# A change to a kernel

A Trainium2 kernel in raw Bass. Each change is traced through the code before it is run; then its result is given, and at the end why.

## The kernel

This version passes the check below. Parts that the changes do not touch are left out, as marked.

~~~python
import concourse.bass as bass
from concourse import mybir
from contextlib import ExitStack
F32 = mybir.dt.float32
F32R = mybir.dt.float32r
BF16 = mybir.dt.bfloat16
I32 = mybir.dt.int32
ALU = mybir.AluOpType
ACT = mybir.ActivationFunctionType
AX = mybir.AxisListType
RMAX = bass.bass_isa.ReduceOp.max
P = 128
D = 512
KT = D // P
BATCH, SEQ = 2, 2048
TOK = BATCH * SEQ
BT = 512
NB = TOK // BT
# ... lines 19 to 27 left out
MAGIC = 1.5 * 2.0 ** 23
# ... lines 29 to 34 left out
for _n, _w in VEC_NAMES:
    VEC[_n] = (_at, _w)
    _at += _w
# ... lines 38 to 47 stand in the diff
    xT = ins["xT"].rearrange("(k p) t -> p k t", p=P)
    out_v = out.rearrange("b s c -> (b s) c").rearrange("(n p) c -> p n c", p=P)
    hs2_d = nc.dram_tensor("hs2_d", (D, TOK), F32, kind="Internal").ap().rearrange("(k p) t -> p k t", p=P)
    x1_d = nc.dram_tensor("x1_d", (TOK, D), F32, kind="Internal").ap().rearrange("(n p) c -> p n c", p=P)
    ctx = ExitStack()
    with ctx:
# ... lines 54 to 69 stand in the diff
    with eng.Fori(0, NB // 2 - 2) as i:
        body(2 * i + 1, 1, True, True)
        body(2 * i + 2, 0, True, True)
# ... lines 73 to 77 left out
def blocks(eng, first, body, last=None):
    first()
    body(0, 0, False, True)
    with eng.Fori(0, NB // 2 - 1) as i:
        body(2 * i + 1, 1, True, True)
        body(2 * i + 2, 0, True, True)
    body(NB - 1, 1, True, False)
    if last:
# ... lines 86 to 92 stand in the diff
            return mem.enter_context(nc.sbuf_tensor(name, shape, dt))
        def sem(name):
            sems.append(nc.alloc_semaphore(name))
            return sems[-1]
        with nc.sbuf_tensor("attn_stage", [P, 5, 2, KT, D], F32) as stage:
            raw = stage[:, :, 1]
# ... lines 99 to 103 left out
        hr = sb("h_parts", [P, 2, 2, KT, BT], F32R)
        hf = sb("h_full", [P, KT, BT])
        rstd = sb("rstd1", [P, BT])
        tr = sb("tanh_r", [P, BT])
        ti = sb("tanh_i", [P, 2, BT])
        a = sb("decay", [P, KT, BT])
        a2 = sb("decay_sq", [P, KT, BT])
# ... lines 111 to 117 stand in the diff
        carry = sb("carry", [P, KT, 1])
        small = sb("small", [P, 96])
        half_b = sb("half_b", [P, 2 * KT])
# ... lines 121 to 123 left out
        sty2 = small[:, 12:20].rearrange("p (k b) -> p k b", b=BATCH)
        dem = small[:, 20:28].rearrange("p (k b) -> p k b", b=BATCH)
        mhalf = small[:, 28:36]
# ... lines 127 to 133 stand in the diff
        s_sty_ps, s_dem_ps, s_dem_in, s_dem = sem("style_ps"), sem("demod_ps"), sem("demod_in"), sem("demod_done")
        s_dch, s_sp, s_tab, s_c4 = sem("setup_dve_chain"), sem("softplus_act"), sem("tab_done"), sem("decay_rate")
        s_abs, s_sty, s_sty2 = sem("alpha_abs"), sem("style_done"), sem("style_squared")
        names = ["cond_wT", "fc_wT", "fc_r_wT", "fc_i_wT", "fc_gate_wT"]
        parts = [cw] + [gw[:, n] for n in range(4)]
        w_loaded = [sem(f"w1_loaded{n}") for n in range(5)]
# ... lines 140 to 142 left out
        x_loaded, x_high, x_low = sem("x_loaded"), sem("x_high"), sem("x_low")
        y_ps, y_evac, y_clip, y_sq = sem("y_ps"), sem("y_evac"), sem("y_clipped"), sem("y_squared")
        cur_done = sem("cur_tab_done")
        sq_add, ms_ps, rms, rinv = sem("sq_added"), sem("mean_sq_ps"), sem("rms_done"), sem("rstd_done")
        h_full, h_high, h_low = sem("h_full_done"), sem("h_high"), sem("h_low")
        hs_ps, r_ps, i_ps, g_ps = sem("hs_ps"), sem("r_ps"), sem("i_ps"), sem("gate_ps")
        r_evac, i_evac, a_exp, a_min = sem("r_evac"), sem("i_evac"), sem("decay_exp"), sem("decay_min")
        i_one, a_sq, u_done, q_done = sem("i_plus_one"), sem("decay_squared"), sem("u_done"), sem("q_done")
        s_done, carry_s, scanned, g_evac = sem("s_done"), sem("carry_done"), sem("scanned"), sem("gate_evac")
        og_done, hs2_done, hs2_stored = sem("og_done"), sem("hs2_done"), sem("hs2_stored")
        C, HS, R, I = ps[0:2], ps[2:4], ps[4:6], ps[6:8]
        G = [R[0], I[0], R[1], I[1]]
# ... lines 155 to 172 stand in the diff
                sp.dma_start(vec[:], ins["vec"]).then_inc(s_vec, 16)
                sp.dma_start(condT, ins["condT"]).then_inc(s_cond, 16)
                sp.dma_start(aff, ins["affT"].rearrange("(k p) o -> p k o", p=P)).then_inc(s_aff, 16)
                load(0)
                load_weights(1)
                load(1)
                load_weights(2)
                load_weights(3)
                load_weights(4)
# ... lines 182 to 189 stand in the diff
                        if b == 0:
                            pe.wait_ge(w_low, k + 1)
                        pe.wait_ge(x_high, KT * b + k + 1)
                        pe.wait_ge(x_low, KT * b + k + 1)
# ... lines 194 to 196 left out
                i.then_inc(y_ps, 1)
            def project(b):
                pe.wait_ge(x_high, KT * (b + 1))
                pe.wait_ge(x_low, KT * (b + 1))
# ... lines 201 to 209 left out
            def mean_square(b, dst=C[0]):
                pe.wait_ge(sq_add, 3 * (b + 1))
                pe.matmul(dst[:], ones[:], hf[:, 0, :], start=True, stop=True).then_inc(ms_ps, 1)
            def product(q, bank, w, m, done, first=False):
# ... lines 214 to 221 left out
            def gates(b, q, m):
# ... lines 223 to 232 left out
                early = isinstance(b, int) and b == 0 and m == 0
# ... lines 234 to 240 left out
                if m >= 2:
                    pe.wait_ge(i_evac, KT * b + m - 1)
# ... lines 243 to 245 left out
            def body(b, q, nxt, nxt2):
                if nxt and not (isinstance(b, int) and b == 0):
                    project(b + 1)
                gates(b, q, 0)
# ... lines 250 to 255 stand in the diff
                for m in range(KT):
                    pe.wait_ge((r_evac, i_evac)[m % 2], KT * b + 3 + m // 2)
                    product(q, G[m], 3, m, g_ps)
            def prepare():
# ... lines 260 to 275 left out
                for m in range(KT):
                    if m < 2:
                        pe.wait_ge(y_evac, m + 1)
                    else:
                        pe.wait_ge(y_evac, KT + m - 1)
                    project_early(1, m)
# ... lines 282 to 289 stand in the diff
                act.wait_ge(y_ps, KT * b)
                for k in range(KT):
                    act.activation(xr[:, 0, k, :], xin[:, k, :], ACT.Copy,
                                   scale=cur[:, q, k:k + 1]).then_inc(x_high, 1)
            def y_tile(b, q, m):
                if not (isinstance(b, int) and b < 2):
                    act.wait_ge(hs2_done, KT * (b - 2) + m + 1)
                act.wait_ge(y_ps, KT * b + m + 1)
                act.activation(y[:, q, m, :], C[m % 2][:], ACT.Identity, scale=cur[:, q, KT + m:KT + m + 1],
                               bias=v("cond_bias", m)).then_inc(y_evac, 1)
            def squares(b, q):
                act.wait_ge(h_high, KT * b)
                act.wait_ge(h_low, KT * b)
                for m in range(KT):
                    act.wait_ge(y_clip, KT * b + m + 1)
                    act.activation(hf[:, m, :], y[:, q, m, :], ACT.Square).then_inc(y_sq, 1)
            def root(b):
                act.wait_ge(ms_ps, b + 1)
                act.wait_ge(h_full, KT * b)
                act.activation(rstd[:], C[0][:], ACT.Sqrt, bias=eps6).then_inc(rms, 1)
            def h_parts(b, q):
                if not (isinstance(b, int) and b < 2):
                    act.wait_ge(g_ps, KT * (b - 1))
                for k in range(KT):
                    act.wait_ge(h_full, KT * b + k + 1)
                    act.activation(hr[:, q, 0, k, :], hf[:, k, :], ACT.Copy).then_inc(h_high, 1)
            def decay(b, q, m):
# ... lines 317 to 322 left out
                act.activation(ti[:, m % 2, :], I[m % 2][:], ACT.Tanh, scale=0.5,
                               bias=half_b[:, KT + m:KT + m + 1]).then_inc(i_evac, 1)
                act.wait_ge(r_evac, KT * b + m + 1)
                act.wait_ge(scanned, KT * b)
                act.activation(a[:, m, :], tr[:], ACT.Exp, scale=c4[:, m:m + 1],
                               bias=c4[:, m:m + 1]).then_inc(a_exp, 1)
            def body(b, q, nxt, nxt2):
                if nxt:
# ... lines 331 to 336 left out
                    squares(b + 1, 1 - q)
                if nxt2:
                    x_parts(b + 2, q)
# ... lines 340 to 350 stand in the diff
                                   bias=quarter).then_inc(q_done, 1)
                for m in range(KT):
                    act.wait_ge(g_ps, KT * b + m + 1)
                    act.wait_ge(og_done, KT * b + max(m - 1, 0))
                    act.activation(gl[:, m % 2, :], G[m][:], ACT.Gelu, bias=v("gate_b", m)).then_inc(g_evac, 1)
            def split_high(n, ks=range(KT)):
                act.wait_ge(w_loaded[n], 16)
                for k in ks:
                    act.activation(parts[n][:, 0, k], raw[:, n, k], ACT.Copy, scale=w_scale(n, k)).then_inc(w_high, 1)
            def x_early(b):
                act.wait_ge(x_loaded, 16 * (b + 1))
# ... lines 362 to 364 left out
            def y_early(b, m):
                act.wait_ge(y_ps, KT * b + m + 1)
                act.activation(y[:, b, m, :], YB[b][m][:], ACT.Identity, scale=dem[:, m, 0:1],
                               bias=v("cond_bias", m)).then_inc(y_evac, 1)
# ... lines 369 to 371 left out
            def prepare():
# ... lines 373 to 397 left out
                act.wait_ge(ms_ps, 1)
                act.activation(rstd[:], MS0[:], ACT.Sqrt, bias=eps6).then_inc(rms, 1)
                y_early(1, 1)
                split_high(3)
                h_parts(0, 0)
# ... lines 403 to 408 stand in the diff
                for m in range(KT):
                    pool.wait_ge(a_min, KT * b + m + 1)
                    pool.wait_ge(s_done, KT * b)
                    pool.tensor_tensor(a2[:, m, :], a[:, m, :], a[:, m, :], ALU.mult).then_inc(a_sq, 1)
                for m in range(KT):
                    pool.wait_ge(og_done, KT * b + m + 1)
                    pool.tensor_tensor(u[:, m, :], u[:, m, :], y[:, q, m, :], ALU.add).then_inc(hs2_done, 1)
            def prepare():
# ... lines 417 to 424 stand in the diff
                    dve.scalar_tensor_tensor(out=XP[b][:, 1, k, :], in0=xin[:, k, :], scalar=sty[:, k, 0:1],
                                             in1=XP[b][:, 0, k, :].bitcast(F32), op0=ALU.mult,
                                             op1=ALU.subtract).then_inc(x_low, 1)
            def x_low_part(b, q):
                dve.wait_ge(y_evac, KT * (b - 1))
                dve.tensor_scalar(cur[:, q, :], tab[:, b, :], 1.0, None, ALU.mult).then_inc(cur_done, 1)
                for k in range(KT):
                    dve.wait_ge(x_high, KT * b + k + 1)
                    dve.scalar_tensor_tensor(out=xr[:, 1, k, :], in0=xin[:, k, :], scalar=cur[:, q, k:k + 1],
                                             in1=xr[:, 0, k, :].bitcast(F32), op0=ALU.mult,
                                             op1=ALU.subtract).then_inc(x_low, 1)
# ... lines 436 to 440 left out
            def add_squares(b):
                dve.wait_ge(y_sq, KT * (b + 1))
                dve.tensor_tensor(hf[:, 0, :], hf[:, 0, :], hf[:, 1, :], ALU.add).then_inc(sq_add, 1)
                dve.tensor_tensor(hf[:, 2, :], hf[:, 2, :], hf[:, 3, :], ALU.add).then_inc(sq_add, 1)
                dve.wait_ge(sq_add, 3 * b + 2)
                dve.tensor_tensor(hf[:, 0, :], hf[:, 0, :], hf[:, 2, :], ALU.add).then_inc(sq_add, 1)
            def normalise(b, q):
                dve.wait_ge(rms, b + 1)
                dve.reciprocal(rstd[:], rstd[:]).then_inc(rinv, 1)
                dve.wait_ge(rinv, b + 1)
                for k in range(KT):
                    dve.tensor_tensor(hf[:, k, :], y[:, q, k, :], rstd[:], ALU.mult).then_inc(h_full, 1)
                for k in range(KT):
                    dve.wait_ge(h_high, KT * b + k + 1)
                    dve.tensor_tensor(hr[:, q, 1, k, :], hf[:, k, :], hr[:, q, 0, k, :].bitcast(F32),
                                      ALU.subtract).then_inc(h_low, 1)
# ... lines 457 to 467 left out
            def body(b, q, nxt, nxt2):
                if nxt:
# ... lines 470 to 473 left out
                    add_squares(b + 1)
                if nxt2:
                    x_low_part(b + 2, q)
# ... lines 477 to 484 stand in the diff
                for m in range(KT):
                    dve.wait_ge(q_done, KT * b + m + 1)
                    dve.wait_ge(u_done, KT * b + m + 1)
                    dve.tensor_tensor(u[:, m, :], u[:, m, :], a2[:, m, :], ALU.mult).then_inc(s_done, 1)
                for m in range(KT):
# ... lines 490 to 492 left out
                    dve.wait_ge(og_done, KT * b)
                    dve.tensor_tensor_scan(so[:, m, :], a[:, m, :], u[:, m, :], carry[:, m, :],
                                           ALU.mult, ALU.add).then_inc(scanned, 1)
# ... lines 496 to 499 left out
            def split_low(n, ks=range(KT)):
                for k in ks:
                    dve.wait_ge(w_high, KT * n + k + 1)
                    if n == 0:
                        dve.wait_ge(s_wsq, k + 1)
                    dve.scalar_tensor_tensor(out=parts[n][:, 1, k], in0=raw[:, n, k], scalar=w_scale(n, k),
                                             in1=parts[n][:, 0, k].bitcast(F32), op0=ALU.mult,
                                             op1=ALU.subtract).then_inc(w_low, 1)
            def prepare():
                done = [0]
# ... lines 510 to 553 left out
                clip(1, 1, [0])
                normalise(0, 0)
                split_low(3)
# ... lines 557 to 579 stand in the diff
        for w, name, where in ((gw[n], "mlp_gate_wT", (G0, G1, G2)[n]), (fw[n], "mlp_fc_wT", (F0, F1, F2)[n])):
            chunks.append((ins[name].rearrange("(k p) o -> p k o", p=P)[:, :, cols],
                           at(f"raw_{name}{n}", [P, KT, D], where + HALF)[:], w[:, 0], w[:, 1], True))
        chunks.append((ins["out_wT"].rearrange("(k p) o -> p k o", p=P)[:, ks],
                       at(f"raw_out{n}", [P, KT, D], (O0, O1, O2)[n] + HALF)[:], ow[n][:, 0], ow[n][:, 1], False))
    NEXT = 3
    w_loaded = [sem(f"w2_loaded{n}") for n in range(len(chunks))]
    w_high, w_low = sem("w2_high"), sem("w2_low")
    z_loaded = (sem("hs2_loaded0"), sem("hs2_loaded1"))
    sq_done, sq_add, ms_ps, rms, rinv = (sem("hs2_squared"), sem("sq2_added"), sem("mean_sq2_ps"),
                                         sem("rms2_done"), sem("rstd2_done"))
    h_full, h_high, h_low = sem("h2_full_done"), sem("h2_high"), sem("h2_low")
# ... lines 592 to 599 stand in the diff
    T = [G[0], G[1], G[0], FB[0]]
    last_of = {"gate": g_ps, "fc": f_ps, "out": o_ps, "tokens": t_ps, "x1": r1, "hs2": r2, "stored": x_stored,
               "product": p_full, "gelu": g_evac, "h_full": h_full, "h_high": h_high, "h_low": h_low, "mean": ms_ps}
    LAST = FT * (NB - 1)
    cleared = sem("attention_cleared")
    attention_sems = sorted(x.num for x in sems)
    assert attention_sems == list(range(attention_sems[0], attention_sems[-1] + 1))
# ... lines 607 to 617 stand in the diff
            sp.dma_start(xt[:], x_nat[:, bass.ds(TT * b, TT), :]).then_inc(x_loaded, 16)
            if prev and nxt:
# ... lines 620 to 648 stand in the diff
        def product(b, bank, w, j, done):
            if j % KT == 0:
                wait_weights(b, 3 * (j // KT) + w)
            for k in range(KT):
                if j == 0 and w == 0:
                    pe.wait_ge(h_high, KT * b + k + 1)
                    pe.wait_ge(h_low, KT * b + k + 1)
# ... lines 656 to 658 left out
            i.then_inc(done, 1)
        def project_out(b, prev, j):
            if j % KT == 0:
                wait_weights(b, 3 * (j // KT) + 2)
            pe.wait_ge(p_high, FT * b + j + 1)
# ... lines 664 to 669 stand in the diff
                                  start=j == 0 and n == 0, stop=j == FT - 1 and n == 2)
            i.then_inc(o_ps, 1)
        def to_tokens(b, q, t):
            if t == 0:
                pe.wait_ge(zb_done, KT * (b + 1))
            if t < 2:
                pe.wait_ge(g_evac, FT * b + t + 5)
            elif t == 2:
                pe.wait_ge(g_evac, FT * b + FT - 1)
# ... lines 679 to 685 stand in the diff
                if prev and j == 0:
                    pe.wait_ge(r2, TT * b)
                if j >= 2:
                    pe.wait_ge(g_evac, FT * b + j - 1)
                if j - 2 in T_AT:
                    pe.wait_ge(r2, TT * b + T_AT[j - 2] + 1)
# ... lines 692 to 696 left out
                if nxt and j == MS:
                    pe.wait_ge(rms, b + 2)
                if not nxt:
                    ready(j)
# ... lines 701 to 712 stand in the diff
                if not nxt:
                    ready(FT)
                to_tokens(b, q, t)
# ... lines 716 to 730 stand in the diff
            for k in range(KT):
                act.activation(high[:, k], raw[:, k], ACT.Copy, scale=v("norm2_w", k) if scaled else 1.0)\
                   .then_inc(w_high, 1)
        def squares(b, q):
            act.wait_ge(z_loaded[q], 16 * half_count(b))
            if not (isinstance(b, int) and b == 0):
# ... lines 737 to 748 stand in the diff
            for k in range(KT):
                act.wait_ge(h_full, KT * b + k + 1)
                act.activation(hr[:, 0, k, :], hf[:, k, :], ACT.Copy).then_inc(h_high, 1)
        def body(b, q, prev, nxt):
            for j in range(FT):
                act.wait_ge(g_ps, FT * b + j + 1)
                if prev or j:
                    act.wait_ge(p_full, FT * b + j)
                act.activation(gg[:], G[j % 2][:], ACT.Gelu, bias=v("mlp_gate_b", j)).then_inc(g_evac, 1)
                act.wait_ge(p_full, FT * b + j + 1)
                if prev or j > 1:
                    act.wait_ge(o_ps, FT * b + max(j - 1, 0))
                act.activation(pr[:, j % 2, 0, :], pf[:], ACT.Copy).then_inc(p_high, 1)
                if not prev and NEXT + j < len(chunks):
                    split_high(NEXT + j)
                if nxt and j == SQ:
                    squares(b + 1, 1 - q)
# ... lines 766 to 802 stand in the diff
                dve.wait_ge(w_high, KT * n + k + 1)
                dve.scalar_tensor_tensor(out=low[:, k], in0=raw[:, k], scalar=v("norm2_w", k) if scaled else 1.0,
                                         in1=high[:, k].bitcast(F32), op0=ALU.mult, op1=ALU.subtract)\
                   .then_inc(w_low, 1)
        def add_squares(b):
            dve.wait_ge(sq_done, KT * (b + 1))
            dve.tensor_tensor(hf[:, 0, :], hf[:, 0, :], hf[:, 1, :], ALU.add).then_inc(sq_add, 1)
            dve.tensor_tensor(hf[:, 2, :], hf[:, 2, :], hf[:, 3, :], ALU.add).then_inc(sq_add, 1)
            dve.wait_ge(sq_add, 3 * b + 2)
            dve.tensor_tensor(hf[:, 0, :], hf[:, 0, :], hf[:, 2, :], ALU.add).then_inc(sq_add, 1)
        def normalise(b, q):
            dve.wait_ge(rms, b + 1)
# ... lines 815 to 823 stand in the diff
                dve.tensor_tensor(hr[:, 1, k, :], hf[:, k, :], hr[:, 0, k, :].bitcast(F32),
                                  ALU.subtract).then_inc(h_low, 1)
        def add_hs2(b, t):
            if t == 0:
                dve.wait_ge(x_loaded, 16 * (b + 1))
            dve.wait_ge(t_ps, TT * b + t + 1)
            dve.tensor_tensor(xt[:, t, :], T[t][:], xt[:, t, :], ALU.add).then_inc(r2, 1)
        def body(b, q, prev, nxt):
            for j in range(FT):
                dve.wait_ge(g_evac, FT * b + j + 1)
# ... lines 834 to 836 left out
                dve.scalar_tensor_tensor(out=pf[:], in0=FB[j % 2][:], scalar=v("mlp_fc_b", j), in1=gg[:],
                                         op0=ALU.add, op1=ALU.mult).then_inc(p_full, 1)
# ... lines 839 to 843 left out
                if nxt and j == SQ + 1:
                    add_squares(b + 1)
                if nxt and j == MS - 1:
                    normalise(b + 1, 1 - q)
# ... lines 848 to 854 stand in the diff
                h_low_part(b + 1)
            else:
                fronts()
            dve.wait_ge(o_ps, FT * (b + 1))
# ... lines 859 to 883 stand in the diff
    w1 = [at(f"int_w1_{n}", [P, 2, KT, D], w, F32R) for n, w in enumerate(W1_AT)]
    w2 = at("int_w2", [P, 2, KT, D], O2, F32R)
    tables = at("gain_tables", [P, 3, D], HR_AT, F32R)
# ... lines 887 to 917 left out
    hidin = small("cond_hidden_in", [P, 3, KT, BATCH])
    c_st = small("cond_stats", [P, 8])
    c_mv = small("cond_mean_var", [P, 4])
# ... lines 921 to 927 stand in the diff
    c_rows = [at(f"cond_rows{n}", [P, D], O0 + 2 * KB * n) for n in range(3)]
    hid_rows = at("cond_hidden_rows", [P, D], O0 + 6 * KB)
    part_rows = at("cond_part_rows", [P, D], O0 + 8 * KB)
# ... lines 931 to 935 left out
    raw = {0: at("raw_w1_0", [P, KT, D], G0 + HALF), 1: at("raw_w1_1", [P, KT, D], F0 + HALF),
# ... lines 937 to 941 left out
    t_hi = at("table_high", [P, 4, D], F2 + 6 * KB, F32R)
    zero_t = at("zero_row", [P, D], F2 + 14 * KB)
    rraw = ut
# ... lines 945 to 951 stand in the diff
             "amax_done", "scale_done", "inv_done", "q_mul", "q_clip", "q_cast", "added", "x_st", "x_ag", "x_ve",
             "x_rs", "xh_done", "h_gain", "h_bias", "h_st", "h_ag", "h_ve", "h_rs", "hn_done", "ids_set", "x_fence", "h_fence", "u_fence", "g_fence"]
# ... lines 954 to 956 left out
    stored = [sem(f"f_stored{t}") for t in range(TT)]
    LASTJ = FT * (NB - 1)
    ld = {n: sem("p_" + n) for n in ("small", "rows", "c_rows", "tables", "w2", "rhs", "mw1", "mw2")
# ... lines 960 to 973 left out
    setup, SETUP = sem("p_setup"), {"states": 1, "half": 2, "sum": 3, "ident": 4}
# ... lines 975 to 982 left out
    fronts = {"x": ["tx"], "h": ["th", "gh"], "t": ["tt", "gt"], "s": ["gs"]}
# ... lines 984 to 1023 left out
    def bank(kind, k):
        return next(bank_of[n] for n, it in enumerate(items) if it[0] == kind and it[1] == k)
    def sync_program(sp, mlp):
        def load(b):
            sp.dma_start(x1t[:], x1_d[:, bass.ds(TT * b, TT), :]).then_inc(S["x1_loaded"], 16)
# ... lines 1029 to 1047 left out
        def body(b, q, prev, nxt):
# ... lines 1049 to 1056 left out
        def early():
            sp.wait_ge(cleared, 1)
            sp.wait_ge(mlp["h_full"], KT * NB)
            sp.wait_ge(mlp["mean"], NB)
            for name, dst in (("aw", aw[:]), ("rowid", rowid[:]), ("id_pw", id_all[:])):
                sp.dma_start(dst, ins[name]).then_inc(ld["small"], 16)
            sp.wait_ge(setup, SETUP["states"])
            sp.dma_start(sT[:, :, 0:BATCH], ins["states"].rearrange("p (k b) -> p k b", b=BATCH))\
              .then_inc(ld["mw1"], 16)
            sp.wait_ge(mlp["tokens"], TT * (NB - 1))
            load(0)
            sp.wait_ge(mlp["gate"], LASTJ + KT)
            sp.wait_ge(mlp["fc"], LASTJ + KT)
            for i in range(3):
                sp.dma_start(mw1[:, W1_ROW[i]:W1_ROW[i] + W1_K[i]],
                             ins[f"W1_{i}"].rearrange("(k p) o -> p k o", p=P)).then_inc(ld["mw1"], 16)
            for i in range(3):
                sp.dma_start(mw2[i][:], ins[f"W2_{i}"].rearrange("(k p) o -> p k o", p=P)).then_inc(ld["mw2"], 16)
            sp.wait_ge(mlp["out"], LASTJ + KT)
            sp.dma_start(b16[:], ins["b16"]).then_inc(ld["c_rows"], 16)
            for n in range(3):
                sp.dma_start(c_rows[n][0:3 * BATCH], ins["cond_rows"][:, n]).then_inc(ld["c_rows"], 16)
            sp.wait_ge(vec_ps, 1)
            load_slot(0)
            load_slot(1)
            sp.wait_ge(mlp["gate"], LASTJ + 2 * KT)
            sp.wait_ge(mlp["fc"], LASTJ + 2 * KT)
            for j in (2, 3, 4, 5):
                load_slot(j)
            sp.wait_ge(mlp["fc"], LASTJ + 3 * KT)
            for n, name in enumerate(("cp16", "tm16", "ms16")):
                sp.dma_start(tab_raw[:, n, :], ins[name]).then_inc(ld["tables"], 16)
            sp.wait_ge(S["ids_set"], 1)
            load_ids(0)
# ... lines 1091 to 1101 left out
        def run():
            blocks(sp, prepare, body, tail)
            for t in range(TT):
                sp.wait_ge(stored[t], 16 * NB)
        return early, run
    def tensor_program(pe, mlp, FB):
# ... lines 1108 to 1128 left out
        def emit(b, q, n):
            kind, k, _ = items[n]
            dst = bank_of[n]
            if kind in ("tx", "th", "tt"):
                if kind == "tx":
                    src = x1t
                    pe.wait_ge(S["x1_loaded"], 16 * (b + 1))
                elif kind == "th":
                    src = hn
                    pe.wait_ge(S["hn_done"], TT * (b + 1))
                else:
                    src = xh[q]
# ... lines 1141 to 1228 left out
        def body(b, q, prev, nxt):
# ... lines 1230 to 1244 left out
        def last(b):
# ... lines 1246 to 1251 left out
            used = {}
# ... lines 1253 to 1259 left out
        def early(j):
            bank = FB[(j + 1) % 2]
# ... lines 1262 to 1314 left out
        def ready(j):
# ... lines 1316 to 1329 left out
        def tokens():
# ... lines 1331 to 1336 left out
        def run():
            blocks(pe, prepare, body, last)
        return early, ready, tokens, run
    def scalar_program(act, mlp, FB):
# ... lines 1341 to 1352 left out
        def front_high(b, s):
            o, k = steps[s]
            if o == "x":
                act.wait_ge(S["tx_ps"], KT * b + k + 1)
                src = bank("tx", k)[:]
            else:
                act.wait_ge(S["prod"], 3 * KT * b + prod_no(o, k) + 1)
                src = tf[:, prod_no(o, k) % 2, :]
# ... lines 1361 to 1365 left out
        def centre(which, b, t, src, dst, pre, done):
            act.wait_ge(S[pre + "_rs"], 2 * (b + 1))
            act.activation(dst, src, ACT.Identity, scale=rstd[:, which, t:t + 1],
                           bias=shift[:, which, t:t + 1]).then_inc(S[done], 1)
        def x_centre(b, q, ts=range(TT)):
# ... lines 1371 to 1374 left out
        def h_centre(b, ts=range(TT)):
            for t in ts:
                centre(HS, b, t, hn[:, t, :], hn[:, t, :], "h", "hn_done")
        def u_centre(b, ts=range(TT)):
            for t in ts:
                centre(US, b, t, ut[:, t, :], ut[:, t, :], "u", "u_norm")
        def q_mul(b, t):
            act.wait_ge(S["inv_done"], TT * b + t + 1)
            act.activation(ut[:, t, :], ut[:, t, :], ACT.Copy, scale=sc[:, 2, t:t + 1],
                           bias=MAGIC).then_inc(S["q_mul"], 1)
# ... lines 1385 to 1446 left out
        def split_high(i):
            slot, n = SLOT[i]
            act.wait_ge(ld[f"slot{slot}"], 16)
            act.activation(w1[n][:, 0], raw[slot][:], ACT.Copy, scale=wm[:, slot:slot + 1]).then_inc(w_hi, 1)
# ... lines 1451 to 1494 left out
        def run():
            blocks(act, prepare, body, last)
# ... lines 1497 to 1537 left out
                pool.tensor_tensor(ut[:, t, :], ut[:, t, :], xres[:, t % 2, :], ALU.add).then_inc(S["added"], 1)
# ... lines 1539 to 1575 left out
        def moments(which, b, src, ready, pre, free, tiles=range(TT)):
# ... lines 1577 to 1786 left out
        def split_low(slot, n):
            dve.wait_ge(w_hi, n)
            dve.wait_ge(tb_ps, 1)
            dve.scalar_tensor_tensor(out=w1[n][:, 1], in0=raw[slot][:], scalar=wm[:, slot:slot + 1],
                                     in1=w1[n][:, 0].bitcast(F32), op0=ALU.mult, op1=ALU.subtract).then_inc(w_lo, 1)
# ... lines 1792 to 1841 left out
                    dve.tensor_tensor(ut[:, r, :], ut[:, r, :], xres[:, r % 2, :], ALU.add).then_inc(S["added"], 1)
        def run():
            blocks(dve, prepare, body, last)
# ... lines 1845 to 1902 left out
    ins = {n: nc.dram_tensor(n, a.shape, mybir.dt.from_np(a.dtype), kind="ExternalInput").ap()
           for n, a in arrays.items()}
# ... lines 1905 to 1908 left out
~~~

## The check

Each version is built for the chip and then run in the instruction-level simulator with its race detector on. The run must end, and the outputs must be finite and agree with the reference within bounds. A version can fail by a data race, a semaphore race, a deadlock, NaN or inf, wrong values, a read of memory that it has not written, or a refusal by the build. The simulator fills memory that was never written with NaN and refuses most reads of bytes that still belong to an earlier tile.

## Change 1, to the kernel above

~~~diff
--- before.py
+++ after.py
@@ -38,10 +38,8 @@
 NVEC = _at
 PASSES = [(0, 0), (0, 1), (1, 0)]
 KB = 1024
-G0, F0, O0, G1, F1, O1, G2, F2, O2 = (16 * KB * n for n in range(9))
-Z0, Z1, HF_AT, HR_AT, GG_AT, PF_AT, PR_AT, XT_AT, SMALL_AT = (144 * KB, 152 * KB, 160 * KB, 168 * KB, 184 * KB, 186 * KB,
-                                                              188 * KB, 196 * KB, 204 * KB)
-ONES_AT, EPS_AT = SMALL_AT + 2048, SMALL_AT + 2560
+G0, O0, G1, F1, O1, F0, HF_AT, Z1, XT_AT, HR_AT = (KB * n for n in (0, 16, 32, 48, 64, 80, 96, 104, 112, 120))
+G2, Z0, RSTD_AT, PR_AT, F2, O2, GG_AT, PF_AT, SMALL_AT = (KB * n for n in (136, 152, 160, 162, 170, 186, 202, 204, 206))
 HALF = 8 * KB
 def adaln_attn_ffn_kernel(nc, ins, out):
     x_nat = ins["x"].rearrange("(n p) c -> p n c", p=P)
@@ -54,16 +52,18 @@
         ps = [ctx.enter_context(nc.psum_tensor(f"bank{i}", [P, 512], F32)) for i in range(8)]
         vec = ctx.enter_context(nc.sbuf_tensor("vec_sb", [P, NVEC], F32))
         ident = ctx.enter_context(nc.sbuf_tensor("ident_sb", [P, P], F32))
+        ones = ctx.enter_context(nc.sbuf_tensor("ones_mean", [P, P], F32))
+        eps6 = ctx.enter_context(nc.sbuf_tensor("eps6", [P, 8], F32))[:, 0:1]
         def v(name, k=None):
             a, w = VEC[name]
             return vec[:, a:a + w] if k is None else vec[:, a + k:a + k + 1]
         base = nc.sbuf_base
         def at(name, shape, where, dt=F32):
             return nc.alloc_sbuf_tensor_at(name, shape, dt, offset=base + where)
-        sems = []
+        def following(sems, marks):
+            return mlp_half(nc, at, sems, marks, ps, vec, v, ident, ones, eps6, ins, x_nat, hs2_d, x1_d, out_v)
         with nc.Block() as block:
-            handover = attention_half(nc, block, sems, ps, vec, v, ident, ins, xT, hs2_d)
-            mlp_half(nc, at, block, sems, handover, ps, vec, v, ident, ins, x_nat, hs2_d, x1_d, out_v)
+            attention_half(nc, block, following, ps, vec, v, ident, ones, eps6, ins, xT, hs2_d)
 def two_ahead(eng, first, body):
     first()
     body(0, 0, True, True)
@@ -86,7 +86,8 @@
         last(NB)
 def tile_of(tokens, n):
     return tokens[:, bass.ds(n, 1), :].rearrange("p n c -> p (n c)")
-def attention_half(nc, block, sems, ps, vec, v, ident, ins, xT, hs2_d):
+def attention_half(nc, block, following, ps, vec, v, ident, ones, eps6, ins, xT, hs2_d):
+    sems = []
     mem = ExitStack()
     with mem:
         def sb(name, shape, dt=F32):
@@ -111,7 +112,6 @@
         u = sb("u", [P, KT, BT])
         so = sb("scan_out", [P, KT, BT])
         gl = sb("gelu_out", [P, 2, BT])
-        ones = sb("ones_mean", [P, P])
         tab = sb("block_tab", [P, NB, 2 * KT])
         cur = sb("cur_tab", [P, 2, 2 * KT])
         keep = sb("keep", [P, NB])
@@ -127,7 +127,6 @@
         c4 = small[:, 36:40]
         sp_t = [small[:, 40 + 4 * i:44 + 4 * i] for i in range(4)]
         quarter = small[:, 60:61]
-        eps6 = small[:, 61:62]
         wsq = hf
         s_small, s_wsq = [sem(f"small_loaded{n}") for n in range(4)], sem("cond_w_squared")
         s_vec, s_cond, s_aff, s_ident = s_small
@@ -155,18 +154,24 @@
         YB = [[C[0], C[1], HS[0], HS[1]], [C[0], C[1], C[0], C[1]]]
         MS0 = R[0]
         XP = [xr, hr[:, 1]]
+        mlp = following(sems, {"projected": y_ps, "x_split": x_low, "h_high": h_high, "h_low": h_low, "hs": hs_ps, "r": r_ps,
+                               "i": i_ps, "gates": g_ps, "added": hs2_done, "stored": hs2_stored, "gelu": g_evac,
+                               "u": u_done, "scanned": scanned, "product": og_done, "decay": r_evac, "input": i_evac,
+                               "one": i_one, "square": a_sq, "root": q_done, "last": u})
         @block.sync
         def _(sp):
             def load(b):
                 if not (isinstance(b, int) and b == 0):
                     sp.wait_ge(x_low, KT * b)
                 sp.dma_start(xin[:], xT[:, :, bass.ts(b, BT)]).then_inc(x_loaded, 16)
+            early, run = mlp["sync"](sp)
             def body(b, q, nxt, nxt2):
                 if nxt2:
                     load(b + 2)
-                if nxt:
-                    sp.wait_ge(hs2_done, KT * (b + 1))
-                    sp.dma_start(hs2_d[:, :, bass.ts(b, BT)], u[:]).then_inc(hs2_stored, 16)
+                if not nxt:
+                    early()
+                sp.wait_ge(hs2_done, KT * (b + 1))
+                sp.dma_start(hs2_d[:, :, bass.ts(b, BT)], u[:]).then_inc(hs2_stored, 16)
             def load_weights(n):
                 sp.dma_start(raw[:, n], ins[names[n]].rearrange("(k p) o -> p k o", p=P)).then_inc(w_loaded[n], 16)
             def prepare():
@@ -182,8 +187,10 @@
                 sp.dma_start(ident[:], ins["ident"]).then_inc(s_ident, 16)
                 sp.wait_ge(s_ident, 16)
             two_ahead(sp, prepare, body)
+            run()
         @block.tensor
         def _(pe):
+            early, run = mlp["tensor"](pe)
             def project_early(b, m):
                 for k in range(KT):
                     if m == 0:
@@ -250,6 +257,8 @@
                 if nxt:
                     mean_square(b + 1)
                 for m in range(1, KT):
+                    if not nxt and m == 3:
+                        early()
                     gates(b, q, m)
                 if isinstance(b, int) and b == 0:
                     pe.wait_ge(w_low, KT * 5)
@@ -282,8 +291,10 @@
                     if m == 0:
                         mean_square(0, MS0)
             two_ahead(pe, prepare, body)
+            run()
         @block.scalar
         def _(act):
+            early, run = mlp["scalar"](act)
             def x_parts(b, q):
                 act.wait_ge(x_loaded, 16 * (b + 1))
                 act.wait_ge(cur_done, b - 1)
@@ -340,11 +351,19 @@
                 decay(b, q, 0)
                 if nxt:
                     root(b + 1)
+                else:
+                    early(0)
                 decay(b, q, 1)
                 if nxt:
                     h_parts(b + 1, 1 - q)
+                else:
+                    early(1)
                 decay(b, q, 2)
+                if not nxt:
+                    early(2)
                 decay(b, q, 3)
+                if not nxt:
+                    early(3)
                 for m in range(KT):
                     act.wait_ge(a_sq, KT * b + m + 1)
                     act.activation(a2[:, m, :], a2[:, m, :], ACT.Sqrt, scale=-0.25,
@@ -403,6 +422,7 @@
                 split_high(4)
                 act.wait_ge(s_c4, 2)
             two_ahead(act, prepare, body)
+            run()
         @block.gpsimd
         def _(pool):
             def body(b, q, nxt, nxt2):
@@ -417,8 +437,10 @@
                 pool.wait_ge(s_dem_in, 1)
                 pool.tensor_tensor(small[:, 20:28], small[:, 20:28], mhalf, ALU.pow).then_inc(s_dem, 1)
             two_ahead(pool, prepare, body)
+            mlp["gpsimd"](pool)
         @block.vector
         def _(dve):
+            early, run = mlp["vector"](dve)
             def x_low_early(b):
                 for k in range(KT):
                     dve.wait_ge(x_high, KT * b + k + 1)
@@ -477,8 +499,12 @@
                 tile(b, q, 0)
                 if nxt:
                     normalise(b + 1, 1 - q)
+                else:
+                    early(0)
                 for m in range(1, KT):
                     tile(b, q, m)
+                    if not nxt:
+                        early(m)
                 dve.wait_ge(scanned, KT * b)
                 dve.tensor_scalar(carry[:], so[:, :, BT - 1:BT], keep[:, bass.ds(b, 1)], None,
                                   ALU.mult).then_inc(carry_s, 1)
@@ -557,23 +583,21 @@
                 clip(1, 1, [1])
                 split_low(4)
             two_ahead(dve, prepare, body)
-        return {"last": u, "stored": hs2_stored, "hs2": hs2_done, "gates": g_ps, "u": u_done, "i_one": i_one}
-def mlp_half(nc, at, block, sems, handover, ps, vec, v, ident, ins, x_nat, hs2_d, x1_d, out_v):
+            run()
+def mlp_half(nc, at, sems, att, ps, vec, v, ident, ones, eps6, ins, x_nat, hs2_d, x1_d, out_v):
     def sem(name):
         return nc.alloc_semaphore(name)
     gw = [at(f"mlp_gate_w{n}", [P, 2, KT, D], w, F32R) for n, w in enumerate((G0, G1, G2))]
     fw = [at(f"mlp_fc_w{n}", [P, 2, KT, D], w, F32R) for n, w in enumerate((F0, F1, F2))]
     ow = [at(f"mlp_out_w{n}", [P, 2, KT, D], w, F32R) for n, w in enumerate((O0, O1, O2))]
-    z = at("hs2", [P, 2, KT, BT], Z0)
+    z = [at("hs2_even", [P, KT, BT], Z0), at("hs2_odd", [P, KT, BT], Z1)]
     hf = at("h2_full", [P, KT, BT], HF_AT)
     hr = at("h2_parts", [P, 2, KT, BT], HR_AT, F32R)
     gg = at("gelu2", [P, BT], GG_AT)
     pf = at("product_full", [P, BT], PF_AT)
     pr = at("product_parts", [P, 2, 2, BT], PR_AT, F32R)
     xt = at("x_tiles", [P, TT, D], XT_AT)
-    rstd = at("rstd2", [P, BT], SMALL_AT)
-    ones = at("ones_mean2", [P, P], ONES_AT)
-    eps6 = at("eps6b", [P, 1], EPS_AT)
+    rstd = at("rstd2", [P, BT], RSTD_AT)
     chunks = []
     for n in range(F // D):
         cols, ks = slice(n * D, (n + 1) * D), slice(n * KT, (n + 1) * KT)
@@ -592,8 +616,9 @@
     g_ps, f_ps, g_evac, p_full = sem("mlp_gate_ps"), sem("mlp_fc_ps"), sem("gelu2_done"), sem("p_full_done")
     p_high, p_low, o_ps, t_ps = sem("p_high"), sem("p_low"), sem("mlp_out_ps"), sem("hs2_tok_ps")
     x_loaded, x_stored, zb_done = sem("xt_loaded"), sem("x1_stored"), sem("hs2_plus_bias")
-    r1, r2, setup = sem("mlp_added"), sem("hs2_added"), sem("setup2")
-    A, G, FB = ps[0:4], ps[4:6], ps[6:8]
+    r1, r2 = sem("mlp_added"), sem("hs2_added")
+    A, G, FB = ps[4:8], ps[0:2], ps[2:4]
+    MS0 = ps[0]
     SQ = 5
     MS = 8
     T_AT = {4: 0, 5: 1}
@@ -607,11 +632,32 @@
     for x in sems:
         nc.release_semaphore(x)
     ffn = conditioned_ffn(nc, at, cleared, ps, vec, v, ident, ins, x1_d, out_v)
-    @block.sync
-    def _(sp):
-        early, run = ffn["sync"](sp, last_of)
+    def sync_program(sp):
+        last_early, last_run = ffn["sync"](sp, last_of)
         def load(b, q):
-            sp.dma_start(z[:, q], hs2_d[:, :, bass.ts(b, BT)]).then_inc(z_loaded[q], 16)
+            sp.dma_start(z[q][:], hs2_d[:, :, bass.ts(b, BT)]).then_inc(z_loaded[q], 16)
+        def load_weights(n):
+            src, raw = chunks[n][0:2]
+            sp.dma_start(raw, src).then_inc(w_loaded[n], 16)
+        def early():
+            sp.wait_ge(att["h_high"], KT * NB)
+            sp.wait_ge(att["h_low"], KT * NB)
+            load(0, 0)
+            sp.wait_ge(att["projected"], KT * NB)
+            load_weights(0)
+            load_weights(1)
+            for done in ("hs", "r", "i"):
+                sp.wait_ge(att[done], KT * NB)
+            for n in (2, 3, 4):
+                load_weights(n)
+            sp.wait_ge(att["gates"], KT * NB)
+            for n in (5, 6):
+                load_weights(n)
+        def first():
+            load(1, 1)
+            sp.wait_ge(att["stored"], 16 * NB)
+            for n in (7, 8):
+                load_weights(n)
         def body(b, q, prev, nxt):
             if prev:
                 sp.wait_ge(x_stored, 16 * b)
@@ -620,29 +666,18 @@
                 sp.wait_ge(t_ps, TT * b)
                 load(b + 1, 1 - q)
             if not nxt:
-                early()
+                last_early()
             sp.wait_ge(r1, TT * (b + 1))
             sp.dma_start(x1_d[:, bass.ds(TT * b, TT), :], xt[:]).then_inc(x_stored, 16)
-        def first():
-            sp.wait_ge(handover["gates"], KT * NB)
-            sp.wait_ge(handover["stored"], 16 * (NB - 1))
-            load(0, 0)
-            for n, (src, raw, _, _, _) in enumerate(chunks):
-                sp.dma_start(raw, src).then_inc(w_loaded[n], 16)
-                if n == 0:
-                    sp.wait_ge(handover["hs2"], KT * NB)
-                    sp.dma_start(hs2_d[:, :, bass.ts(NB - 1, BT)], handover["last"][:]).then_inc(handover["stored"], 16)
-                if n == NEXT:
-                    sp.wait_ge(handover["stored"], 16 * NB)
-                    load(1, 1)
-        blocks(sp, first, body)
-        run()
-    @block.tensor
-    def _(pe):
-        early, ready, tokens, run = ffn["tensor"](pe, last_of, FB)
-        def mean_square(b):
+        def run():
+            blocks(sp, first, body)
+            last_run()
+        return early, run
+    def tensor_program(pe):
+        last_early, ready, tokens, last_run = ffn["tensor"](pe, last_of, FB)
+        def mean_square(b, bank):
             pe.wait_ge(sq_add, 3 * (b + 1))
-            pe.matmul(FB[0][:], ones[:], hf[:, 0, :], start=True, stop=True).then_inc(ms_ps, 1)
+            pe.matmul(bank[:], ones[:], hf[:, 0, :], start=True, stop=True).then_inc(ms_ps, 1)
         def wait_weights(b, n):
             if isinstance(b, int) and b == 0:
                 pe.wait_ge(w_low, KT * (n + 1))
@@ -664,6 +699,8 @@
             pe.wait_ge(p_low, FT * b + j + 1)
             if j == 0 and prev:
                 pe.wait_ge(r1, TT * b)
+            if j == 0 and not prev:
+                pe.wait_ge(att["gelu"], KT * NB)
             for t in range(TT):
                 for n, (s, w) in enumerate(PASSES):
                     i = pe.matmul(A[t][:], pr[:, j % 2, s, t * P:(t + 1) * P], ow[j // KT][:, w, j % KT, :],
@@ -679,7 +716,7 @@
             else:
                 pe.wait_ge(p_full, FT * b + FT - 1)
             for k in range(KT):
-                i = pe.transpose(T[t][:, k * P:(k + 1) * P], z[:, q, k, t * P:(t + 1) * P], ident[:])
+                i = pe.transpose(T[t][:, k * P:(k + 1) * P], z[q][:, k, t * P:(t + 1) * P], ident[:])
             i.then_inc(t_ps, 1)
         def body(b, q, prev, nxt):
             for j in range(FT):
@@ -701,12 +738,12 @@
                 product(b, FB[j % 2], 1, j, f_ps)
                 if nxt and j == MS - 1:
                     pe.wait_ge(p_full, FT * b + MS - 1)
-                    mean_square(b + 1)
+                    mean_square(b + 1, FB[0])
                 if j in T_AT:
                     to_tokens(b, q, T_AT[j])
                 if not nxt:
                     pe.wait_ge(p_full, LAST + j)
-                    early(j)
+                    last_early(j)
                 if j >= 1:
                     project_out(b, prev, j - 1)
             for t in range(2, TT):
@@ -716,15 +753,16 @@
             if not nxt:
                 tokens()
             project_out(b, prev, FT - 1)
+        def early():
+            mean_square(0, MS0)
         def first():
-            pe.wait_ge(setup, 2)
-            mean_square(0)
             pe.wait_ge(rms, 1)
-        blocks(pe, first, body)
-        run()
-    @block.scalar
-    def _(act):
-        early, run = ffn["scalar"](act, last_of, FB)
+        def run():
+            blocks(pe, first, body)
+            last_run()
+        return early, run
+    def scalar_program(act):
+        last_early, last_run = ffn["scalar"](act, last_of, FB)
         def split_high(n):
             _, raw, high, _, scaled = chunks[n]
             act.wait_ge(w_loaded[n], 16)
@@ -737,12 +775,12 @@
                 act.wait_ge(h_high, KT * b)
                 act.wait_ge(h_low, KT * b)
             for k in range(KT):
-                act.activation(hf[:, k, :], z[:, q, k, :], ACT.Square).then_inc(sq_done, 1)
+                act.activation(hf[:, k, :], z[q][:, k, :], ACT.Square).then_inc(sq_done, 1)
         def root(b):
             act.wait_ge(ms_ps, b + 1)
             if not (isinstance(b, int) and b == 0):
                 act.wait_ge(h_full, KT * b)
-            act.activation(rstd[:], FB[0][:], ACT.Sqrt, bias=eps6[:]).then_inc(rms, 1)
+            act.activation(rstd[:], (MS0 if isinstance(b, int) and b == 0 else FB[0])[:], ACT.Sqrt, bias=eps6).then_inc(rms, 1)
         def h_parts(b):
             if not (isinstance(b, int) and b == 0):
                 act.wait_ge(f_ps, FT * b)
@@ -766,37 +804,37 @@
                 if nxt and j == MS - 1:
                     root(b + 1)
                 if not nxt:
-                    early(j)
+                    last_early(j)
             if nxt:
                 h_parts(b + 1)
+        def early(m):
+            if m == 0:
+                act.wait_ge(att["projected"], KT * NB)
+                squares(0, 0)
+            elif m == 1:
+                split_high(0)
+            elif m == 2:
+                split_high(1)
+            elif m == 3:
+                root(0)
+                h_parts(0)
         def first():
-            act.wait_ge(handover["u"], KT * NB)
-            act.wait_ge(handover["i_one"], KT * NB)
-            squares(0, 0)
-            split_high(0)
-            act.wait_ge(setup, 2)
-            act.wait_ge(handover["hs2"], KT * NB)
-            root(0)
-            h_parts(0)
-            split_high(1)
+            act.wait_ge(att["added"], KT * NB)
             split_high(2)
-            act.wait_ge(handover["stored"], 16 * NB)
-        blocks(act, first, body)
-        run()
-    @block.gpsimd
-    def _(pool):
-        pool.wait_ge(z_loaded[1], 16)
-        pool.wait_ge(ms_ps, 1)
+            act.wait_ge(att["stored"], 16 * NB)
+        def run():
+            blocks(act, first, body)
+            last_run()
+        return early, run
+    def gpsimd_program(pool):
+        pool.wait_ge(x_loaded, 16)
+        pool.wait_ge(g_ps, 1)
         pool.wait_ge(g_evac, 1)
         pool.wait_ge(p_full, 1)
         pool.sem_clear(range(attention_sems[0], attention_sems[-1] + 1)).then_inc(cleared, 1)
         ffn["gpsimd"](pool, last_of)
-    @block.vector
-    def _(dve):
-        early, fronts, run = ffn["vector"](dve, last_of, FB)
-        dve.wait_ge(handover["hs2"], KT * NB)
-        dve.memset(ones[:], 1.0 / D).then_inc(setup, 1)
-        dve.memset(eps6[:], 1e-6).then_inc(setup, 1)
+    def vector_program(dve):
+        last_early, fronts, last_run = ffn["vector"](dve, last_of, FB)
         def split_low(n):
             _, raw, high, low, scaled = chunks[n]
             for k in range(KT):
@@ -815,9 +853,9 @@
             dve.reciprocal(rstd[:], rstd[:]).then_inc(rinv, 1)
             dve.wait_ge(rinv, b + 1)
             for k in range(KT):
-                dve.tensor_tensor(hf[:, k, :], z[:, q, k, :], rstd[:], ALU.mult).then_inc(h_full, 1)
+                dve.tensor_tensor(hf[:, k, :], z[q][:, k, :], rstd[:], ALU.mult).then_inc(h_full, 1)
             for k in range(KT):
-                dve.tensor_scalar(z[:, q, k, :], z[:, q, k, :], v("out_b", k), None, ALU.add).then_inc(zb_done, 1)
+                dve.tensor_scalar(z[q][:, k, :], z[q][:, k, :], v("out_b", k), None, ALU.add).then_inc(zb_done, 1)
         def h_low_part(b):
             for k in range(KT):
                 dve.wait_ge(h_high, KT * b + k + 1)
@@ -848,7 +886,7 @@
                 if j in T_AT:
                     add_hs2(b, T_AT[j])
                 if not nxt:
-                    early(j)
+                    last_early(j)
             for t in range(2, TT):
                 add_hs2(b, t)
             if nxt:
@@ -859,25 +897,34 @@
             for t in range(TT):
                 dve.wait_ge(r2, TT * b + t + 1)
                 dve.tensor_tensor(xt[:, t, :], A[t][:], xt[:, t, :], ALU.add).then_inc(r1, 1)
+        def early(m):
+            if m == 1:
+                add_squares(0)
+                split_low(0)
+            elif m == 2:
+                split_low(1)
+            elif m == 3:
+                normalise(0, 0)
+                h_low_part(0)
         def first():
-            add_squares(0)
-            split_low(0)
-            normalise(0, 0)
-            h_low_part(0)
-            split_low(1)
             split_low(2)
-            dve.wait_ge(handover["stored"], 16 * NB)
-        blocks(dve, first, body)
-        run()
+            dve.wait_ge(att["stored"], 16 * NB)
+        def run():
+            blocks(dve, first, body)
+            last_run()
+        return early, run
+    return {"sync": sync_program, "tensor": tensor_program, "scalar": scalar_program, "gpsimd": gpsimd_program,
+            "vector": vector_program}
 def conditioned_ffn(nc, at, cleared, ps, vec, v, ident, ins, x1_d, out_v):
     def sem(name):
         return nc.alloc_semaphore(name)
-    used = [SMALL_AT]
+    used = [RSTD_AT]
     def small(name, shape, dt=F32):
         size = 2 if dt == BF16 else 4
         for n in shape[1:]:
             size *= n
         used[0] += (size + 31) // 32 * 32
+        assert used[0] <= RSTD_AT + 2 * KB
         return at(name, shape, used[0] - (size + 31) // 32 * 32, dt)
     GROUP = 32
     W1_AT = (G1, G0, F0, F1)
@@ -921,7 +968,7 @@
     rstd = small("rstds", [P, 3, TT])
     sc = small("token_scale", [P, 3, TT])
     shift = small("mean_shift", [P, 3, TT])
-    identb = small("ident_bf16", [P, P], BF16)
+    identb = at("ident_bf16", [P, P], SMALL_AT, BF16)
     W1_K, W1_ROW = [2, 1, 1], [0, 2, 3]
     mw1 = at("cond_w1", [P, KT, D], G0)
     mw2 = [at("cond_w2_0", [P, KT, D], G0 + HALF), at("cond_w2_1", [P, KT, D], F0), at("cond_w2_2", [P, KT, D], F0 + HALF)]
@@ -945,7 +992,7 @@
     am = xres
     SLOT = [(0, 1), (1, 2), (5, 3)]
     XS, HS, US = 0, 1, 2
-    A, ring = ps[0:4], [ps[4], ps[6], ps[5], ps[7]]
+    A, ring = ps[4:8], [ps[0], ps[2], ps[1], ps[3]]
     names = ["x1_loaded", "ids_loaded", "oh_done", "idx_now_done", "tx_ps", "th_ps", "tt_ps", "gather_ps",
              "op_high", "op_low", "prod", "t_evac", "qt_ps", "qt_evac", "ff_ps", "ff_evac", "z_ps", "z_tile", "z_full",
              "z_high", "z_low", "u_ps", "u_evac", "u_st", "u_ag", "u_ve", "u_rs", "u_norm", "u_gain", "u_bias",
~~~

### Trace

1. Hunks in order.
 - Offsets: every MLP and FFN region from G0 to SMALL_AT moves; ONES_AT and EPS_AT go; RSTD_AT appears.
 - Kernel head: `ones` and `eps6` become outer SBUF tensors, passed to both halves; `following` builds the MLP half from inside the attention half.
 - `attention_half`: own `sems`; local `ones` and `eps6` go; `mlp = following(sems, {...})`.
 - Sync: the last block calls `early()`, then makes the last `hs2_d` store itself.
 - Tensor: `early()` before `gates(b, q, 3)` of the last block. Scalar and vector: `early(0..3)` between its tiles. Every engine then calls `run()`.
 - MLP: `z` becomes two tensors; A, G, FB move to ps[4:8], ps[0:2], ps[2:4]; MS0 is ps[0]; `setup` goes; `project_out` gains a wait on `att["gelu"]`; the gpsimd waits before `sem_clear` change.
 - FFN: small tensors from RSTD_AT, `identb` at SMALL_AT, `A` and `ring` on the new banks.

2. Space. The old explicit layout ended at 204 KB + 2564 bytes (`eps6b`). The new one ends at 206 KB + 256 (`identb`), which is 204 KB + 2304. The base grows by 512 for `ones` and 32 for `eps6`, so the end moves 284 bytes further. NVEC is left out, so the total cannot be formed. The new assert on `used[0]` depends on shapes left out as well.

3. First early load: `load(0, 0)` writes Z0, 152 to 160 KB. The tensors before `hr` are left out; taking them as 120 KB, the printed sizes put `hr` at 120 to 152 and attention `hf` at 152 to 160. Can `hf` still be read? `sp.wait_ge(att["h_high"], KT * NB)` and the same for `h_low` require 32 each, the last readers in `h_parts(7)` and `normalise(7)`. Closed on that layout. Block 0 of `hs2_d` must be stored by then; the guard on rewriting `u` sits in left-out lines.

4. Early weights. Chunks 0 and 1 are loaded after `projected` reaches 32, the last reads of the projection weights and x parts. Chunks 2, 3, 4 follow `hs`, `r`, `i` at 32; chunks 5 and 6 follow `gates` at 32. Chunks 7 and 8 follow `att["stored"]` at 128. The waits on `projected`, `hs`, `r`, `i` and `gates` each name the last consumer of the matching weight region under the assumed order.

5. Can the interleaved early work deadlock in block 7? PE before `gates(7, 1, 3)` waits `sq_add` 3. DVE gives it in `early(1)`, after tiles 0 and 1, once scalar `early(0)` has issued `squares(0, 0)`. Those need decay 0 and 1, fed by PE gates 0 and 1, already issued. DVE `split_low(0)` needs scalar `early(1)`, which needs `w_loaded[0]`, issued by sync after `projected`. Then PE issues gates 3, scalar does decay 3 and `root(0)` on `ms_ps` 1, DVE `normalise(0, 0)` takes `rms` 1, and `h_parts(0)` and `h_low_part(0)` alternate by `h_full` and `h_high`. No cycle in the printed lines.

6. PSUM. `mean_square(0, MS0)` writes ps[0], the attention's C[0]. Scalar's `root(7)` read of C[0] precedes `squares(0, 0)` on scalar, and PE's `sq_add` wait follows that. FB is ps[2:4], the old HS; its evacuation is in left-out lines, and the first `product` waits for `h_low` from DVE, after its last tile. A is ps[4:8], the old R and I, read last by the attention Gelu. `pe.wait_ge(att["gelu"], KT * NB)` stands in `project_out` when `j == 0 and not prev`, so the banks themselves are guarded.

7. That wait is on an attention semaphore, though, and gpsimd clears them all: `pool.sem_clear(range(attention_sems[0], attention_sems[-1] + 1))`. `g_evac` of the attention is in `sems`, and is counted to 32 by the scalar engine. Must every engine have passed its last attention wait before the clear? The pool waits are `x_loaded` 16, `g_ps` 1, `g_evac` 1, `p_full` 1.
 - Sync: the x load is in body 0, after `first()` and its `att["stored"]` wait. Ordered.
 - Scalar: MLP `g_evac` 1 comes after `first()` with its `added` and `stored` waits. Ordered.
 - Vector: `p_full` 1 comes after its `first()`. Ordered.
 - Tensor: `g_ps` 1 is the gate product of j = 0.

8. PE body 0 by hand: j = 0 does the gate product (`g_ps` 1) and the fc product (`f_ps` 1), with no `project_out`. j = 1 does both products, and only then `if j >= 1: project_out(b, prev, j - 1)` calls `project_out(0, prev, 0)`. There it waits for weights, `p_high` 1 and `p_low` 1, then for attention `gelu` at 32. So `g_ps` 1 is raised well before that wait. `p_full` 1 does not help: it follows `f_ps` 1 of j = 0, and is itself upstream of `p_high` 1 and `p_low` 1. `x_loaded` comes from sync and depends on no later PE step. The clear and PE's wait are therefore both downstream of `p_full` 1 with nothing between them.

9. What happens on each order? If the clear lands first, `gelu` reads 0, its producer is finished, and PE can wait for ever; the number is also released by `nc.release_semaphore(x)` and available to the FFN. If PE waits first, the value is 32 and work continues. Timing: after `stored` reaches 128, sync queues chunks 7 and 8 and x, three 1 MiB loads. The Trainium skill's DMA page puts the SBUF fabric at about 436 GB/s, so `x_loaded` probably comes some 7 µs or more later, while `p_low` 1 needs only a few vector and scalar operations after `stored`. PE probably gets through first, so a hang is unlikely, but timing is not order. The architecture overview states that engines synchronise only through semaphores, and none joins these two.

10. Remaining places. `load(1, 1)` goes to 104 to 112 KB, `y[:, 0]` in the assumed layout, after sync's own `hs2_done` 32 wait, so the pool's reads of block 6 are over. `xt` at 112 waits through `stored`. `gg` and `pf` lie over `gl` and the small tables; scalar waits `added` and DVE writes `pf` only after `g_evac` 1, following scalar's attention reads. `rstd2` takes the old `rstd`, whose readers raised `h_full` before scalar's `h_parts(7)`. `hr` at 120 KB is `hr[:, 0]` of block 6, whose gates scalar has awaited. The writes of the shared `ones` and `eps6` are in left-out lines.

11. Weighing: the certain fault is the clear of the attention semaphores, unordered against PE's `gelu` wait in `project_out(0)`, present on every schedule; the hang occurs only on some. A race detector that checks clears against waits should report it when the pool clears or PE waits. The forecast is a semaphore race, with deadlock as the second possibility.

Verdict before the run: it fails with a semaphore race (chance of passing: 6 in 100).

### Result

The version failed with a semaphore race.

~~~text
SemaphoreRace: Pool (I-8600) clears semaphore 153:gate_evac from 32 to 0 and is not ordered after PE (I-2270)'s wait for it >= 32, which this update can make false again: on hardware the wait may pass before that, after it, or never.
~~~

## Trying a fix

Steps 7 to 9 found it: Pool's clear of `gate_evac` (153, 32 to 0) races with PE's `att["gelu"]` wait for 32, because `pool.wait_ge(g_ps, 1)` counts an earlier product. Pool needs a PE signal after that wait: `o_ps` 1, ending the same `project_out`.

~~~diff
--- before.py
+++ after.py
@@ -829,5 +829,5 @@
     def gpsimd_program(pool):
         pool.wait_ge(x_loaded, 16)
-        pool.wait_ge(g_ps, 1)
+        pool.wait_ge(o_ps, 1)
         pool.wait_ge(g_evac, 1)
         pool.wait_ge(p_full, 1)
~~~

The first `o_ps` increment sits on the last matmul of `project_out(0, prev, 0)`, after PE's wait on `att["gelu"]`, so the clear follows it. The matmul needs nothing from Pool in the printed lines, so no cycle appears. `g_evac`, `p_full` and `x_loaded` still cover the other engines. The later clear could expose a fault in the FFN's left-out lines or its moved regions, which the first failure may have hidden; a pass is more likely. Chance of passing: 82 in 100.

The patched version passed the check.

The run confirms that the clear now follows PE's wait. It tests neither a chip nor each moved region alone. The patch cures the fault; it gives up only the earlier clear. The forecast's "needs nothing from Pool" is false: before the matmul, scalar's `first` waits `act.wait_ge(att["added"], KT * NB)`, counted by Pool's `hs2_done`. Pool raises those before `gpsimd_program`, so no cycle follows.

## Why change 1 failed

The rule comes from the message: a clear must be ordered after a wait that it can make false. In the kernel before the change, `project_out` held no attention wait, and pool's `ms_ps` 1 came from `mean_square(0)` in PE's `first`, so a signal that early was enough. On a chip the version with the change could hang if the clear landed first; that is not run.

The trace in hindsight. The trace's forecast was right. Steps 7 and 8 decided it: step 7 asked which attention wait PE still had ahead of it when the pool clears, and step 8 ran body 0 by hand. Step 1 is false in two details: the offset `G0` stays 0, and Pool calls `mlp["gpsimd"](pool)`, not `run()`; neither bears on the fault. Steps 3, 4, 6 and 10 lean on left-out lines or an assumed attention layout, and step 2 leaves its total open. The patched version's pass settles those doubts for the build and the simulator only. The possible hang of step 9 has the same cause, and the new order removes it; its 7 µs estimate was not timed.

To carry over. When a change adds a wait on a semaphore that another engine clears, or changes what that clear waits for, check that the clear is ordered after each wait that it can make false, directly or through other engines. A signal that the waiting engine sends before its wait does not give that order.
